# A change to a kernel

A Trainium2 kernel in Tile for eight cores. Each change is traced through the code before it is run; then its result is given, and at the end why.

## The inputs

From the reference program:

~~~python
kernel_name = 'mk_decoder_preln_d1_seqx_r4_874529'
~~~

The reference program's inputs, by name, type and shape, before any split over the cores:

~~~text
x: bfloat16 [2, 1024, 256]
ctx_1024: bfloat16 [2, 77, 256]
L0_attn_g1: bfloat16 [256]
L0_attn_Wq: bfloat16 [1024, 256]
L0_attn_Wkv: bfloat16 [128, 256]
L0_attn_Wout: bfloat16 [256, 1024]
L0_attn_g2: bfloat16 [256]
L0_xattn_W_q: bfloat16 [256, 256]
L0_xattn_b_q: bfloat16 [256]
L0_xattn_W_k: bfloat16 [256, 256]
L0_xattn_b_k: bfloat16 [256]
L0_xattn_W_v: bfloat16 [256, 256]
L0_xattn_b_v: bfloat16 [256]
L0_xattn_W_out: bfloat16 [256, 256]
L0_xattn_b_out: bfloat16 [256]
L0_ffn_w_router: bfloat16 [256, 4]
L0_ffn_w_v: bfloat16 [4, 256, 2048]
L0_ffn_w_proj: bfloat16 [4, 1024, 256]
~~~

## The kernel

This version passes the check below. Lines that stand in the diff are not repeated here, as marked.

~~~python
import math
import concourse.bass as bass
import concourse.tile as tile
from concourse import masks, mybir
A = mybir.AluOpType
AF = mybir.ActivationFunctionType
BF = mybir.dt.bfloat16
# ... lines 8 to 13 stand in the diff
    return ap.broadcast_to(sh)
def flat(ap):
    return ap.rearrange("p a b -> p (a b)")
def input_shard_spec():
    return {"x": ("core_a", None, None), "ctx_1024": ("core_a", None, None)}
def kernel(tc, ins, outs):
    nc = tc.nc
    out = outs[0]
    pid = nc.partition_id()
    j = nc.snap(pid % 4)
    x, ctx = ins["x"], ins["ctx_1024"]
    V, S, G, T = nc.vector, nc.scalar, nc.gpsimd, nc.tensor
    with tc.sbuf_pool(name="c", bufs=1) as c, tc.sbuf_pool(name="w", bufs=2) as w, \
            tc.psum_pool(name="ps", bufs=1) as ps:
        def bank(tag, dt=F32):
            n = 1024 if tag in "SV" else 512
            return ps.tile([128, n if dt == F32 else 2 * n], dt, name=tag, tag=tag, bufs=2 if tag == "S" else 1)
        S.preload_act_table_set("natural_log_exp_and_others")
        xo = c.tile([128, 2, 256], BF, name="xo")
        xk = c.tile([128, 8, 256], BF, name="xk")
        wq = c.tile([128, 8, 256], BF, name="wq")
        wkv = c.tile([128, 256], BF, name="wkv")
        g1 = c.tile([128, 2], BF, name="g1")
        xs = x[0].rearrange("(i j) d -> j i d", j=4)
        xsj = xs[bass.ds(j, 1)].rearrange("j (t p) d -> p (j t) d", p=128)
        xkv = x[0].rearrange("(k p) d -> p k d", p=128)
        sy = nc.sync
        wqv = ins["L0_attn_Wq"][:].rearrange("(m p) d -> p m d", p=128)
        nc.scalar.dma_start(out=xk[:, 0:4, :], in_=xkv[:, 0:4, :])
        nc.scalar.dma_start(out=wkv[:], in_=ins["L0_attn_Wkv"][:, :])
        nc.scalar.dma_start(out=wq[:, 0:4, :], in_=wqv[:, 0:4, :])
        sy.dma_start(out=xo[:], in_=xsj)
        sy.dma_start(out=g1[:], in_=ins["L0_attn_g1"][:].rearrange("(t p) -> p t", p=128))
        sy.dma_start(out=wq[:, 4:8, :], in_=wqv[:, 4:8, :])
        sy.dma_start(out=xk[:, 4:8, :], in_=xkv[:, 4:8, :])
        cx = c.tile([77, 256], BF, name="cx")
        sy.dma_start(out=cx[:], in_=ctx[0])
        wx = {}
        for n in ("k", "q", "v", "out"):
            wx[n] = c.tile([128, 2, 256], BF, name="wx" + n)
            sy.dma_start(out=wx[n][:], in_=ins["L0_xattn_W_" + n][:].rearrange("(t p) d -> p t d", p=128))
        wout = c.tile([128, 2, 1024], BF, name="wout")
        sy.dma_start(out=wout[:], in_=ins["L0_attn_Wout"][:].rearrange("(t p) d -> p t d", p=128))
        bq = c.tile([128, 2], BF, name="bq")
        sy.dma_start(out=bq[:], in_=ins["L0_xattn_b_q"][:].rearrange("(t p) -> p t", p=128))
        bk = c.tile([128, 2], BF, name="bk")
        sy.dma_start(out=bk[:], in_=ins["L0_xattn_b_k"][:].rearrange("(t p) -> p t", p=128))
        bvb = c.tile([77, 256], BF, name="bvb")
        sy.dma_start(out=bvb[:], in_=bc(ins["L0_xattn_b_v"][:].unsqueeze(0), 0, 77))
        g2b = c.tile([128, 256], BF, name="g2b")
        sy.dma_start(out=g2b[:], in_=bc(ins["L0_attn_g2"][:].unsqueeze(0), 0, 128))
        bob = c.tile([128, 256], BF, name="bob")
        sy.dma_start(out=bob[:], in_=bc(ins["L0_xattn_b_out"][:].unsqueeze(0), 0, 128))
        wr = c.tile([128, 2, 4], BF, name="wr")
        sy.dma_start(out=wr[:], in_=ins["L0_ffn_w_router"][:].rearrange("(t p) e -> p t e", p=128))
        wv, wp = [], []
        for e in range(4):
            t_ = c.tile([128, 2, 2048], BF, name=f"wv{e}")
            sy.dma_start(out=t_[:], in_=ins["L0_ffn_w_v"][e].rearrange("(t p) h -> p t h", p=128))
            wv.append(t_)
            t_ = c.tile([128, 8, 256], BF, name=f"wp{e}")
            sy.dma_start(out=t_[:], in_=ins["L0_ffn_w_proj"][e].rearrange("(t p) h -> p t h", p=128))
            wp.append(t_)
        zz = c.tile([128, 512], BF, name="zz")
        V.memset(zz[:], 0.0)
        def idle(dst, n, cols=256):
            for _ in range(n):
                T.matmul(dst[:, 0:cols], lhsT=zz[:, 0:128], rhs=zz[:, 0:cols], start=True, stop=True)
        idle(bank("Y"), 6, 512)
        ident = c.tile([128, 128], BF, name="ident")
        masks.make_identity(nc, ident[:])
        epsb = c.tile([128, 1], F32, name="epsb")
        G.memset(epsb[:], EPS)
        eps2 = c.tile([128, 1], F32, name="eps2")
        G.memset(eps2[:], EPS * EPS)
        mhalf = c.tile([128, 1], F32, name="mhalf")
        G.memset(mhalf[:], -0.5)
        ln4 = c.tile([128, 1], F32, name="ln4")
        G.memset(ln4[:], math.log(4.0))
        tiny = c.tile([128, 1], F32, name="tiny")
        G.memset(tiny[:], 1e-37)
        sel = c.tile([128, 2], BF, name="sel")
        G.memset(sel[:], 0.0)
        G.memset(sel[0:64, 0:1], 1.0)
        G.memset(sel[64:128, 1:2], 1.0)
        E16 = c.tile([16, 1024], BF, name="E16")
        G.memset(E16[:], 1.0)
        G.affine_select(out=E16[:], in_=E16[:], pattern=[[1, 1024]], compare_op=A.is_ge, fill=0.0, base=0, channel_multiplier=-64)
        G.affine_select(out=E16[:], in_=E16[:], pattern=[[-1, 1024]], compare_op=A.is_ge, fill=0.0, base=63, channel_multiplier=64)
        B2 = c.tile([128, 128], BF, name="B2")
        G.memset(B2[:], 0.0)
        G.memset(B2[0:64, 0:64], 1.0)
        G.memset(B2[64:128, 64:128], 1.0)
        vaug = c.tile([128, 8, 65], BF, name="vaug")
        G.memset(vaug[:, :, 64:65], 1.0)
        jt = c.tile([128, 32], F32, name="jt")
        G.iota(jt[:], pattern=[[4, 32]], base=0, channel_multiplier=-1, allow_small_or_imprecise_dtypes=True)
        bm = c.tile([128, 8], BF, name="bm")
        G.memset(bm[:], 1.0)
        G.affine_select(out=bm[:], in_=bm[:], pattern=[[-16, 8]], compare_op=A.is_ge, fill=0.0, base=0, channel_multiplier=1)
        G.affine_select(out=bm[:], in_=bm[:], pattern=[[16, 8]], compare_op=A.is_ge, fill=0.0, base=15, channel_multiplier=-1)
        iota4 = c.tile([128, 4], F32, name="iota4")
        G.iota(iota4[:], pattern=[[1, 4]], base=0, channel_multiplier=0, allow_small_or_imprecise_dtypes=True)
        mask = c.tile([128, 32], BF, name="mask")
        thr = c.tile([128, 4, 32], F32, name="thr")
        for jj in range(4):
            V.tensor_scalar(thr[:, jj, :], jt[:], float(jj), 0.0, A.add, A.is_ge)
        V.tensor_copy(mask[:], flat(thr[:, bass.ds(j, 1), :]))
        ptiles = {}
        for d in range(4):
            ptiles[d] = [c.tile([128, 8, 128], BF, name=f"P{d}_{b}") for b in range(4 if d == 0 else 2)]
            for t_ in ptiles[d]:
                if d:
                    G.memset(t_[:, :, 0:32 * d], 0.0)
        lg = []
        for t in range(2):
            t_ = c.tile([128, 8], F32, name=f"lg{t}")
            G.memset(t_[:], -3.0e38)
            lg.append(t_)
        def stats(src_, mv):
            st = w.tile([128, 6], F32, name="st", bufs=4)
            V.bn_stats(st[:], src_)
            V.bn_aggr(mv, st[:])
        def rstd(dst, var):
            ve = w.tile([128, 1], F32, name="ve")
            V.tensor_scalar(ve[:], var, EPS, None, A.add)
            G.tensor_tensor(dst, ve[:], mhalf[:], A.pow)
        def cp(eng, d, s_):
            if eng is S:
                S.copy(d, s_)
            else:
                eng.tensor_copy(d, s_)
        mv = c.tile([128, 10, 2], F32, name="mv")
        rx = c.tile([128, 10], F32, name="rx")
        g1f = c.tile([128, 2], F32, name="g1f")
        xnT = c.tile([128, 2, 1024], BF, name="xnT")
        xoT = c.tile([128, 2, 256], BF, name="xoT")
        wkvT = c.tile([128, 2, 128], BF, name="wkvT")
        wqT = c.tile([128, 2, 1024], BF, name="wqT")
        khT = c.tile([128, 1024], BF, name="khT")
        rk = c.tile([128, 8], F32, name="rk")
        qh = c.tile([128, 8, 256], BF, name="qh")
        woutT = c.tile([128, 8, 256], BF, name="woutT")
        def src(i):
            return xo[:, i, :] if i < 2 else xk[:, i - 2, :]
# ... lines 159 to 252 stand in the diff
                    m = mh * 4 + m_
                    T.matmul(pr[:, m_ * 128:(m_ + 1) * 128], lhsT=E16[:, m * 128:(m + 1) * 128],
# ... lines 255 to 325 stand in the diff
                for i_, n in enumerate(a_):
                    for t in range(2):
                        for o in range(2):
# ... lines 329 to 339 stand in the diff
                            T.matmul(pk[:, o * 77:(o + 1) * 77], lhsT=wT["k"][:, t, o * 128:(o + 1) * 128], rhs=ctxT[:, t, :],
                                     start=(o == 0 and t == 0), stop=True, skip_group_check=True)
                    for t in range(2):
                        T.matmul(pk[0:77, 256:512], lhsT=ctxT[:, t, :], rhs=wT["v"][:, t, :], start=False, stop=(t == 1),
                                 skip_group_check=True)
                    k2 = c.tile([128, 2, 77], BF, name="k2")
                    for o in range(2):
                        V.tensor_scalar(k2[:, o, :], pk[:, o * 77:(o + 1) * 77], bk[:, o:o + 1], None, A.add)
                    G.memset(v2a[:, :, 16:17], 1.0)
                    V.tensor_tensor(v2a[:, :, 0:16], pk[0:77, 256:512].rearrange("p (h d) -> p h d", d=16),
# ... lines 350 to 390 stand in the diff
            V.scalar_tensor_tensor(t1[:], po[:, 0:256], mvv[:, 0:1], g2b[:], A.subtract, A.mult)
            r = w.tile([128, 1], F32, name="rr")
# ... lines 393 to 402 stand in the diff
                    T.matmul(pq[:, o * 128:(o + 1) * 128], lhsT=wT["q"][:, tt, o * 128:(o + 1) * 128], rhs=xnT2[:, tt, :],
                             start=(o == 0 and tt == 0), stop=True, skip_group_check=True)
# ... lines 405 to 410 stand in the diff
                sp = bank("YC"[i_ % 2] if t == 0 else "V")
                for h_ in range(g):
                    h = i_ * g + h_
# ... lines 414 to 419 stand in the diff
                         skip_group_check=True)
            pvv = pv[:, 0:272].rearrange("p (h d) -> p h d", d=17)
            rl = w.tile([128, 16], F32, name="rl2")
# ... lines 423 to 438 stand in the diff
            V.tensor_copy(lg[t][:, 0:4], pl[:, 0:4])
            mx = w.tile([128, 8], F32, name="mx")
            V.max(mx[:], lg[t][:])
            ix = w.tile([128, 8], mybir.dt.uint32, name="ix")
            V.max_index(ix[:], mx[:], lg[t][:])
# ... lines 444 to 454 stand in the diff
                        for n_ in range(4):
                            col = half * 1024 + (u * 4 + n_) * 128
                            for tt in range(2):
# ... lines 458 to 463 stand in the diff
                        th = w.tile([128, 512], BF, name="th")
                        S.activation(th[:], pg[:, 0:512], AF.Tanh, scale=0.5)
                        vb = w.tile([128, 512], BF, name="vb")
                        S.copy(vb[:], pg[:, 512:1024])
                        V.scalar_tensor_tensor(sg[:], th[:], 1.0, pg[:, 0:512], A.add, A.mult)
                        for hf in range(2):
                            hs = slice(hf * 256, hf * 256 + 256)
                            G.tensor_tensor(hv[:, hs], vb[:, hs], sg[:, hs], A.mult)
# ... lines 472 to 494 stand in the diff
            cc.remote_dma_broadcast_einops(every[:], flat(y[:]), remote_sem=recv, repeat="R p f -> S p R f")
            cc.wait_inc(recv, 16, acquire=[every[:]])
        ov = out[:].rearrange("b (t p j) d -> p b j t d", t=2, p=128, j=4)
        for b in range(2):
            for jj in range(4):
                nc.sync.dma_start(out=ov[:, b, jj], in_=every[:, b * 4 + jj, :].rearrange("p (t d) -> p t d", t=2))
~~~

## The check

Each version is built for the chip and then run in the instruction-level simulator with its race detector on. The run must end, and the outputs must be finite and agree with the reference within bounds. A version can fail by a data race, a semaphore race, a deadlock, NaN or inf, wrong values, a read of memory that it has not written, or a refusal by the build. The simulator fills memory that was never written with NaN and refuses most reads of bytes that still belong to an earlier tile. Tile gives a tile its slot at its first write; tiles of one tag take their slots in the order in which the code first writes them, while other ready work may be reordered; a deadlock over slots is found when the kernel is built.

## Change 1, to the kernel above

~~~diff
--- before.py
+++ after.py
@@ -8,6 +8,7 @@
 F32 = mybir.dt.float32
 X = mybir.AxisListType.X
 EPS = 1e-5
+ORDERED = {mybir.EngineType.PE, mybir.EngineType.Activation}
 def bc(ap, axis, n):
     sh = list(ap.shape)
     sh[axis] = n
@@ -159,94 +160,116 @@
         def ln_stats(grp):
             for i in grp:
                 stats(src(i), mv[:, i, :])
-        def ln_group(grp, tag, eng):
+        def ln_r(grp):
             lo, hi = grp[0], grp[-1] + 1
             S.activation(rx[:, lo:hi], mv[:, lo:hi, 1], AF.Ln, bias=eps2[:], scale=1.0 + EPS)
             S.activation(rx[:, lo:hi], rx[:, lo:hi], AF.Exp, scale=-0.5)
+        def ln_x(grp):
+            xs_ = []
+            for i in grp:
+                xn = w.tile([128, 256], BF, name="xn", bufs=6)
+                V.tensor_scalar(xn[:], src(i), mv[:, i, 0:1], rx[:, i:i + 1], A.subtract, A.mult)
+                xs_.append(xn)
+            return xs_
+        def ln_t(grp, xs_, tag, eng):
+            lo, hi = grp[0], grp[-1] + 1
             pt = bank(tag, BF)
             n_ = len(grp) * 128
             for k_, i in enumerate(grp):
-                xn = w.tile([128, 256], BF, name="xn", bufs=4)
-                V.tensor_scalar(xn[:], src(i), mv[:, i, 0:1], rx[:, i:i + 1], A.subtract, A.mult)
                 for t in range(2):
                     o = t * n_ + k_ * 128
-                    T.transpose(pt[:, o:o + 128], xn[:, t * 128:(t + 1) * 128], ident[:])
+                    T.transpose(pt[:, o:o + 128], xs_[k_][:, t * 128:(t + 1) * 128], ident[:])
             d = xoT[:, :, lo * 128:hi * 128] if lo < 2 else xnT[:, :, (lo - 2) * 128:(hi - 2) * 128]
             cp(eng, d, pt[:, 0:2 * n_].rearrange("p (t q) -> p t q", t=2))
-        def kv_group(grp, tv, tk, first):
-            pk = bank(tv)[:, 0:512]
-            for n_ in range(4):
-                kb = grp * 4 + n_
+        def wq_tr(mh, tag):
+            pw = bank(tag, BF)
+            for t in range(2):
+                for m_ in range(4):
+                    f = t * 512 + m_ * 128
+                    T.transpose(pw[:, f:f + 128], wq[:, mh * 4 + m_, t * 128:(t + 1) * 128], ident[:])
+            return pw
+        def wq_ev(mh, t, pw, eng):
+            d, s_ = wqT[:, t, mh * 512:(mh + 1) * 512], pw[:, t * 512:(t + 1) * 512]
+            if eng is S:
+                S.activation(d, s_, AF.Copy, scale=g1f[:, t:t + 1])
+            else:
+                V.tensor_scalar(d, s_, g1f[:, t:t + 1], None, A.mult)
+        def kv_mm(k0, pk):
+            for n_ in range(2):
                 for t in range(2):
-                    T.matmul(pk[:, n_ * 128:(n_ + 1) * 128], lhsT=xnT[:, t, kb * 128:(kb + 1) * 128], rhs=wkvT[:, t, :],
-                             start=(n_ == 0 and t == 0), stop=True, skip_group_check=True)
-            pkv = pk.rearrange("p (n two d) -> p n two d", n=4, two=2)
-            sq = w.tile([128, 4, 64], F32, name="sq")
-            kh = w.tile([128, 4, 2, 64], BF, name="kh")
-            rg = rk[:, grp * 4:grp * 4 + 4]
-            if first:
-                S.activation(sq[:], pkv[:, :, 0, :], AF.Square)
-            else:
-                V.tensor_copy(kh[:, :, 0, :], pkv[:, :, 0, :])
-                V.tensor_copy(vaug[:, grp * 4:grp * 4 + 4, 0:64], pkv[:, :, 1, :])
-                G.tensor_tensor(sq[:], kh[:, :, 0, :], kh[:, :, 0, :], A.mult)
+                    T.matmul(pk[:, n_ * 128:(n_ + 1) * 128], lhsT=xnT[:, t, (k0 + n_) * 128:(k0 + n_ + 1) * 128],
+                             rhs=wkvT[:, t, :], start=(n_ == 0 and t == 0), stop=True, skip_group_check=True)
+        def kv_ss(k0, pk):
+            pkv = pk[:, 0:256].rearrange("p (n two d) -> p n two d", n=2, two=2)
+            rg = rk[:, k0:k0 + 2]
+            sq = w.tile([128, 2, 64], F32, name="sq")
+            S.activation(sq[:], pkv[:, :, 0, :], AF.Square)
             V.tensor_reduce(rg, sq[:], X, A.add)
             V.tensor_scalar(rg, rg, 1e-24, None, A.max)
+        def kv_r(k0):
+            rg = rk[:, k0:k0 + 2]
             S.activation(rg, rg, AF.Ln)
             S.activation(rg, rg, AF.Exp, scale=-0.5, bias=ln4[:])
-            if first:
-                for dup in range(2):
-                    V.tensor_tensor(kh[:, :, dup, :], pkv[:, :, 0, :], bc(rg.unsqueeze(2), 2, 64), A.mult)
-                S.copy(vaug[:, grp * 4:grp * 4 + 4, 0:64], pkv[:, :, 1, :])
-            else:
-                G.tensor_tensor(kh[:, :, 1, :], kh[:, :, 0, :], bc(rg.unsqueeze(2), 2, 64), A.mult)
-                G.tensor_copy(kh[:, :, 0, :], kh[:, :, 1, :])
-            pt = bank(tk, BF)
-            for n_ in range(4):
+        def kv_h(k0, pk, on_act):
+            pkv = pk[:, 0:256].rearrange("p (n two d) -> p n two d", n=2, two=2)
+            kh = w.tile([128, 2, 2, 64], BF, name="kh")
+            for dup in range(2):
+                V.tensor_tensor(kh[:, :, dup, :], pkv[:, :, 0, :], bc(rk[:, k0:k0 + 2].unsqueeze(2), 2, 64), A.mult)
+            cp(S if on_act else V, vaug[:, k0:k0 + 2, 0:64], pkv[:, :, 1, :])
+            return kh
+        def kv_t(k0, kh, tag, eng):
+            pt = bank(tag, BF)
+            for n_ in range(2):
                 T.transpose(pt[:, n_ * 128:(n_ + 1) * 128], flat(kh[:, n_]), ident[:])
-            cp(S if first else V, khT[:, grp * 512:(grp + 1) * 512], pt[:, 0:512])
-        def q_half(t, mh, tq, ssb):
-            tok = slice(t * 128, (t + 1) * 128)
-            pq = bank(tq)
+            cp(eng, khT[:, k0 * 128:(k0 + 2) * 128], pt[:, 0:256])
+        def q_mm(t, mh, pq):
             for m_ in range(4):
                 m = mh * 4 + m_
                 for tt in range(2):
                     T.matmul(pq[:, m_ * 128:(m_ + 1) * 128], lhsT=wqT[:, tt, m * 128:(m + 1) * 128],
-                             rhs=xoT[:, tt, tok], start=(tt == 0 and m_ == 0), stop=True, skip_group_check=True)
+                             rhs=xoT[:, tt, t * 128:(t + 1) * 128], start=(tt == 0 and m_ == 0), stop=True,
+                             skip_group_check=True)
+        def q_sq(pq):
             sq2 = w.tile([128, 512], BF, name="sq2")
-            S.activation(sq2[:], pq[:, 0:512], AF.Square)
+            S.activation(sq2[:], pq, AF.Square)
+            return sq2
+        def q_r(ssb, sq2):
             T.matmul(ssb, lhsT=B2[:], rhs=sq2[:], start=True, stop=True)
             rq = w.tile([128, 512], F32, name="rq")
             S.activation(rq[:], ssb, AF.Ln, bias=tiny[:])
             S.activation(rq[:], rq[:], AF.Exp, scale=-0.5, bias=ln4[:])
-            V.scalar_tensor_tensor(qh[:, mh * 4:mh * 4 + 4, tok], rq[:].rearrange("p (m q) -> p m q", m=4), 6.4e13,
-                                   pq[:, 0:512].rearrange("p (m q) -> p m q", m=4), A.min, A.mult)
+            return rq
+        def q_h(t, mh, pq, rq):
+            V.scalar_tensor_tensor(qh[:, mh * 4:mh * 4 + 4, t * 128:(t + 1) * 128],
+                                   rq[:].rearrange("p (m q) -> p m q", m=4), 6.4e13,
+                                   pq.rearrange("p (m q) -> p m q", m=4), A.min, A.mult)
         def q_late():
             tok = slice(128, 256)
             qr = w.tile([128, 8, 128], BF, name="qr")
             ss = w.tile([128, 16], F32, name="ssq")
+            sq2 = []
             for mh in range(2):
                 pq = bank("CY"[mh])
-                for m_ in range(4):
-                    m = mh * 4 + m_
-                    for tt in range(2):
-                        T.matmul(pq[:, m_ * 128:(m_ + 1) * 128], lhsT=wqT[:, tt, m * 128:(m + 1) * 128],
-                                 rhs=xoT[:, tt, tok], start=(tt == 0 and m_ == 0), stop=True, skip_group_check=True)
+                q_mm(1, mh, pq)
                 V.tensor_copy(flat(qr[:, mh * 4:mh * 4 + 4, :]), pq[:])
-                sq2 = w.tile([128, 4, 128], BF, name="sq2")
-                G.tensor_tensor(sq2[:], qr[:, mh * 4:mh * 4 + 4, :], qr[:, mh * 4:mh * 4 + 4, :], A.mult)
-                pss = bank("CY"[mh])
-                for m_ in range(4):
-                    T.matmul(pss[:, 2 * m_:2 * m_ + 2], lhsT=sq2[:, m_, :], rhs=sel[:], start=(m_ == 0), stop=True,
-                             skip_group_check=True)
-                V.tensor_scalar(ss[:, mh * 8:mh * 8 + 8], pss[:, 0:8], 1e-24 / 256.0, None, A.max)
+                sq2.append(w.tile([128, 4, 128], BF, name="sq2"))
+                V.tensor_tensor(sq2[mh][:], qr[:, mh * 4:mh * 4 + 4, :], qr[:, mh * 4:mh * 4 + 4, :], A.mult)
+                yield
+            pss = bank("C")
+            for m in range(8):
+                T.matmul(pss[:, 2 * m:2 * m + 2], lhsT=sq2[m // 4][:, m % 4, :], rhs=sel[:], start=(m == 0), stop=True,
+                         skip_group_check=True)
+            V.tensor_scalar(ss[:], pss[:, 0:16], 1e-24 / 256.0, None, A.max)
+            yield
             S.activation(ss[:], ss[:], AF.Ln)
             rqb = w.tile([128, 16], BF, name="rqb")
             S.activation(rqb[:], ss[:], AF.Exp, scale=-0.5, bias=ln4[:])
+            yield
             prt = bank("C", BF)
             T.transpose(prt[0:16, 0:128], rqb[:], ident[:])
             rT = w.tile([16, 128], BF, name="rT")
             V.tensor_copy(rT[:], prt[0:16, 0:128])
+            yield
             for mh in range(2):
                 pr = bank("CY"[mh])
                 for m_ in range(4):
@@ -255,71 +278,97 @@
                              rhs=rT[:], start=(m_ == 0), stop=True, skip_group_check=True)
                 V.tensor_tensor(qh[:, mh * 4:mh * 4 + 4, tok], pr[:].rearrange("p (m q) -> p m q", m=4),
                                 qr[:, mh * 4:mh * 4 + 4, :], A.mult)
-        ln_stats((2, 3, 4, 5))
-        ln_stats((0,))
-        ln_group((0,), "C", S)
-        V.tensor_copy(g1f[:], g1[:])
-        pw = bank("Y", BF)
-        for t in range(2):
-            T.transpose(pw[:, t * 128:(t + 1) * 128], wkv[:, t * 128:(t + 1) * 128], ident[:])
-        for t in range(2):
-            V.tensor_scalar(wkvT[:, t, :], pw[:, t * 128:(t + 1) * 128], g1f[:, t:t + 1], None, A.mult)
-        ln_group((2, 3, 4, 5), "S", S)
-        pw = bank("V", BF)
-        for mh in range(2):
-            for t in range(2):
-                f = (mh * 2 + t) * 512
-                for m_ in range(4):
-                    T.transpose(pw[:, f + m_ * 128:f + (m_ + 1) * 128], wq[:, mh * 4 + m_, t * 128:(t + 1) * 128], ident[:])
-                if t == 0:
-                    S.activation(wqT[:, t, mh * 512:(mh + 1) * 512], pw[:, f:f + 512], AF.Copy, scale=g1f[:, t:t + 1])
-                else:
-                    V.tensor_scalar(wqT[:, t, mh * 512:(mh + 1) * 512], pw[:, f:f + 512], g1f[:, t:t + 1], None, A.mult)
-        idle(bank("Y"), 8)
-        kv_group(0, "S", "C", True)
-        ssb = bank("V")
-        for mh in range(2):
-            q_half(0, mh, "S", ssb[:, mh * 512:(mh + 1) * 512])
-        idle(bank("Y"), 8)
+            yield
+        def k_late():
+            for k0 in (4, 6):
+                grp = (k0 + 2, k0 + 3)
+                ln_t(grp, xlate[k0], "C", V)
+                yield
+                pk = bank("Y")
+                kv_mm(k0, pk)
+                kv_ss(k0, pk)
+                yield
+                kv_r(k0)
+                kh = kv_h(k0, pk, False)
+                yield
+                kv_t(k0, kh, "C", V)
+                yield
         cnt = {0: 0, 1: 0, 2: 0, 3: 0}
+        ons = [c.tile([128, 16, 64], BF, name=f"on{t}") for t in range(2)]
         def attention(t):
-            on = c.tile([128, 16, 64], BF, name=f"on{t}")
-            for mh in range(2):
-                pv = bank("V")
-                kbs = list(range(4 * t, 4 * t + 4)) + list(range(4 * t))
-                for kb in kbs:
-                    d = max(kb - 4 * t, 0)
-                    lo = 32 * d
-                    n_ = 128 - lo
-                    sp = bank("S")
-                    idle(sp, 1)
+            on = ons[t]
+            diag = list(range(4 * t, 4 * t + 4))
+            kbs = diag if t == 0 else [0, 1, 2] + diag + [3]
+            steps = [(mh, kb) for mh in range(2) for kb in kbs]
+            st = {}
+            pvs = {}
+            def sc(i):
+                mh, kb = steps[i]
+                lo = 32 * max(kb - 4 * t, 0)
+                n_ = 128 - lo
+                sp = bank("S")
+                for par in range(2):
+                    T.matmul(sp[:, par * 512:par * 512 + 4 * n_].rearrange("p (m q) -> p m q", m=4),
+                             lhsT=khT[par * 64:par * 64 + 64, kb * 128:(kb + 1) * 128],
+                             rhs=qh[par * 64:par * 64 + 64, mh * 4:mh * 4 + 4, t * 128 + lo:t * 128 + 128],
+                             start=True, stop=True)
+                st[i] = sp
+            def ex(i):
+                mh, kb = steps[i]
+                d = max(kb - 4 * t, 0)
+                lo = 32 * d
+                sp = st[i]
+                P = ptiles[d][cnt[d] % len(ptiles[d])]
+                cnt[d] += 1
+                sv = sp[:].rearrange("p (a f) -> p a f", a=2)[:, :, 0:4 * (128 - lo)]
+                S.activation(P[:, :, lo:128], sv if d == 0 else sv.rearrange("p a (m q) -> p a m q", m=4), AF.Exp)
+                if kb >= 4 * t:
+                    G.tensor_tensor(P[:, :, lo:lo + 32], P[:, :, lo:lo + 32], bc(mask[:].unsqueeze(1), 1, 8), A.mult)
+                st[i] = P
+            def pvm(i):
+                mh, kb = steps[i]
+                if kb == kbs[0]:
+                    pvs[mh] = bank("V")
+                pv, P = pvs[mh], st.pop(i)
+                for s_ in range(8):
+                    o = (s_ // 4) * 512 + (s_ % 4) * 65
+                    T.matmul(pv[:, o:o + 65], lhsT=P[:, s_, :], rhs=vaug[:, kb, :],
+                             start=(kb == kbs[0] and s_ % 4 == 0), stop=(kb == kbs[-1]), skip_group_check=True)
+                if kb == kbs[-1]:
+                    pvv = pv[:].rearrange("p (a f) -> p a f", a=2)[:, :, 0:260].rearrange("p a (m d) -> p a m d", m=4)
+                    rl = w.tile([128, 2, 4], F32, name="rl")
+                    V.reciprocal(rl[:], pvv[:, :, :, 64])
+                    onv = on[:].rearrange("p (m a) d -> p a m d", a=2)
                     for par in range(2):
-                        T.matmul(sp[:, par * 512:par * 512 + 4 * n_].rearrange("p (m q) -> p m q", m=4),
-                                 lhsT=khT[par * 64:par * 64 + 64, kb * 128:(kb + 1) * 128],
-                                 rhs=qh[par * 64:par * 64 + 64, mh * 4:mh * 4 + 4, t * 128 + lo:t * 128 + 128],
-                                 start=True, stop=True)
-                    P = ptiles[d][cnt[d] % len(ptiles[d])]
-                    cnt[d] += 1
-                    sv = sp[:].rearrange("p (a f) -> p a f", a=2)[:, :, 0:4 * n_]
-                    S.activation(P[:, :, lo:128], sv if d == 0 else sv.rearrange("p a (m q) -> p a m q", m=4), AF.Exp)
-                    if kb >= 4 * t:
-                        G.tensor_tensor(P[:, :, lo:lo + 32], P[:, :, lo:lo + 32], bc(mask[:].unsqueeze(1), 1, 8), A.mult)
-                    for s_ in range(8):
-                        o = (s_ // 4) * 512 + (s_ % 4) * 65
-                        T.matmul(pv[:, o:o + 65], lhsT=P[:, s_, :], rhs=vaug[:, kb, :],
-                                 start=(kb == kbs[0] and s_ % 4 == 0), stop=(kb == kbs[-1]), skip_group_check=True)
-                pvv = pv[:].rearrange("p (a f) -> p a f", a=2)[:, :, 0:260].rearrange("p a (m d) -> p a m d", m=4)
-                rl = w.tile([128, 2, 4], F32, name="rl")
-                V.reciprocal(rl[:], pvv[:, :, :, 64])
-                onv = on[:].rearrange("p (m a) d -> p a m d", a=2)
-                for par in range(2):
-                    V.tensor_tensor(onv[:, par, mh * 4:mh * 4 + 4, :], pvv[:, par, :, 0:64],
-                                    bc(rl[:, par].unsqueeze(2), 2, 64), A.mult)
-            return on
+                        V.tensor_tensor(onv[:, par, mh * 4:mh * 4 + 4, :], pvv[:, par, :, 0:64],
+                                        bc(rl[:, par].unsqueeze(2), 2, 64), A.mult)
+            n = len(steps)
+            lag = 2
+            sc(0)
+            for i in range(n):
+                ex(i)
+                if i + 1 < n:
+                    sc(i + 1)
+                yield
+                if i >= lag:
+                    pvm(i - lag)
+                yield
+            for i in range(n - lag, n):
+                pvm(i)
+                yield
         ctxT = c.tile([128, 2, 77], BF, name="ctxT")
         kz = c.tile([128, 2, 8, 77], BF, name="kz")
         v2a = c.tile([77, 16, 17], BF, name="v2a")
         wT = {n: c.tile([128, 2, 256], BF, name="wT" + n) for n in ("k", "v", "q", "out")}
+        def wout_prep():
+            for h_ in range(2):
+                pt = bank("Y", BF)
+                for k_ in range(4):
+                    for t in range(2):
+                        f = (k_ * 2 + t) * 128
+                        T.transpose(pt[:, f:f + 128], wout[:, t, (h_ * 4 + k_) * 128:(h_ * 4 + k_ + 1) * 128], ident[:])
+                V.tensor_copy(flat(woutT[:, h_ * 4:h_ * 4 + 4, :]), pt[:])
+                yield
         def xprep():
             for a_ in ("k", "v"), ("q", "out"):
                 pt = bank("Y", BF)
@@ -329,11 +378,13 @@
                             f = ((i_ * 2 + t) * 2 + o) * 128
                             T.transpose(pt[:, f:f + 128], wx[n][:, o, t * 128:(t + 1) * 128], ident[:])
                     V.tensor_copy(flat(wT[n][:]), pt[:, i_ * 512:(i_ + 1) * 512])
+                yield
                 if a_[0] == "k":
                     pt = bank("Y", BF)
                     for t in range(2):
                         T.transpose(pt[:, t * 128:t * 128 + 77], cx[:, t * 128:(t + 1) * 128], ident[:77, :77])
                     V.tensor_copy(ctxT[:], pt[:, 0:256].rearrange("p (t k) -> p t k", k=128)[:, :, 0:77])
+                    yield
                     pk = bank("Y")
                     for o in range(2):
                         for t in range(2):
@@ -350,41 +401,45 @@
                                     bvb[:].rearrange("p (h d) -> p h d", d=16), A.add)
                     for o in range(2):
                         G.tensor_tensor(kz[:, o], bc(k2[:, o, :].unsqueeze(1), 1, 8), bc(bm[:].unsqueeze(2), 2, 77), A.mult)
-            for h_ in range(2):
-                pt = bank("Y", BF)
-                for k_ in range(4):
-                    for t in range(2):
-                        f = (k_ * 2 + t) * 128
-                        T.transpose(pt[:, f:f + 128], wout[:, t, (h_ * 4 + k_) * 128:(h_ * 4 + k_ + 1) * 128], ident[:])
-                V.tensor_copy(flat(woutT[:, h_ * 4:h_ * 4 + 4, :]), pt[:])
-        def ln_T(xsrc, dst):
+                    yield
+        def ln_T(xsrc, dst, wait):
             mvv = w.tile([128, 2], F32, name="mvv")
             stats(xsrc, mvv[:])
             r = w.tile([128, 1], F32, name="rr")
             rstd(r[:], mvv[:, 1:2])
             xn = w.tile([128, 256], BF, name="xn2")
             V.tensor_scalar(xn[:], xsrc, mvv[:, 0:1], r[:], A.subtract, A.mult)
+            for _ in range(wait):
+                yield
             pt = bank("C", BF)
             for t in range(2):
                 T.transpose(pt[:, t * 128:(t + 1) * 128], xn[:, t * 128:(t + 1) * 128], ident[:])
             V.tensor_copy(dst, pt[:, 0:256].rearrange("p (t q) -> p t q", t=2))
+            yield
         x2 = c.tile([128, 2, 256], F32, name="x2")
         xnT3 = c.tile([128, 2, 2, 128], BF, name="xnT3")
         ohs = [c.tile([128, 4], F32, name=f"oh{t}") for t in range(2)]
-        def chain(t, on):
+        def chain(t):
+            on = ons[t]
             oT = w.tile([128, 8, 128], BF, name="oT")
             po = None
-            for mh in range(2):
+            def otr(mh):
                 pt = bank("CV"[mh], BF)
                 for k_ in range(4):
                     kt = mh * 4 + k_
                     T.transpose(pt[:, k_ * 128:(k_ + 1) * 128], flat(on[:, 2 * kt:2 * kt + 2, :]), ident[:])
                 V.tensor_copy(flat(oT[:, mh * 4:mh * 4 + 4, :]), pt[:, 0:512])
-                if mh == 0:
-                    po = bank("C")
+            def omm(mh):
                 for k_ in range(4):
                     kt = mh * 4 + k_
                     T.matmul(po[:, 0:256], lhsT=oT[:, kt, :], rhs=woutT[:, kt, :], start=(kt == 0), stop=(kt == 7))
+            otr(0)
+            yield
+            otr(1)
+            po = bank("C")
+            omm(0)
+            yield
+            omm(1)
             mvv = w.tile([128, 2], F32, name="mvv")
             stats(po[:, 0:256], mvv[:])
             t1 = w.tile([128, 256], F32, name="t1")
@@ -393,10 +448,12 @@
             rstd(r[:], mvv[:, 1:2])
             x1 = w.tile([128, 256], F32, name="x1")
             V.scalar_tensor_tensor(x1[:], t1[:], r[:], xo[:, t, :], A.mult, A.add)
+            for _ in range(2):
+                yield
+            xnT2 = w.tile([128, 2, 128], BF, name="xnT2")
+            yield from ln_T(x1[:], xnT2[:], 3)
             x1b = w.tile([128, 256], F32, name="x1b")
             G.tensor_tensor(x1b[:], x1[:], bob[:], A.add)
-            xnT2 = w.tile([128, 2, 128], BF, name="xnT2")
-            ln_T(x1[:], xnT2[:])
             pq = bank("C")
             for o in range(2):
                 for tt in range(2):
@@ -405,6 +462,7 @@
             q2T = w.tile([128, 2, 128], BF, name="q2T")
             for o in range(2):
                 V.tensor_scalar(q2T[:, o, :], pq[:, o * 128:(o + 1) * 128], bq[:, o:o + 1], None, A.add)
+            yield
             P2 = w.tile([77, 16, 128], BF, name="P2")
             g = 4 if t == 0 else 8
             for i_ in range(16 // g):
@@ -414,6 +472,7 @@
                     T.matmul(sp[0:77, h_ * 128:(h_ + 1) * 128], lhsT=kz[:, h // 8, h % 8, :], rhs=q2T[:, h // 8, :],
                              start=(h_ % 4 == 0), stop=True, skip_group_check=True)
                 S.activation(flat(P2[:, i_ * g:i_ * g + g, :]), sp[0:77, 0:g * 128], AF.Exp, scale=0.25)
+                yield
             pv = bank("YC"[t])
             for h in range(16):
                 T.matmul(pv[:, h * 17:(h + 1) * 17], lhsT=P2[:, h, :], rhs=v2a[:, h, :], start=(h == 0), stop=True,
@@ -423,16 +482,18 @@
             V.reciprocal(rl[:], pvv[:, :, 16])
             o2 = w.tile([128, 16, 16], BF, name="o2")
             V.tensor_tensor(o2[:], pvv[:, :, 0:16], bc(rl[:].unsqueeze(2), 2, 16), A.mult)
+            yield
             o2T = w.tile([128, 2, 128], BF, name="o2T")
             pt = bank("C", BF)
             for q in range(2):
                 T.transpose(pt[:, q * 128:(q + 1) * 128], flat(o2[:, 8 * q:8 * q + 8, :]), ident[:])
             V.tensor_copy(flat(o2T[:]), pt[:, 0:256])
+            yield
             px = bank("C")
             for q in range(2):
                 T.matmul(px[:, 0:256], lhsT=o2T[:, q, :], rhs=wT["out"][:, q, :], start=(q == 0), stop=(q == 1))
             V.tensor_tensor(x2[:, t, :], px[:, 0:256], x1b[:], A.add)
-            ln_T(x2[:, t, :], xnT3[:, t])
+            yield from ln_T(x2[:, t, :], xnT3[:, t], 3)
             pl = bank("C")
             for tt in range(2):
                 T.matmul(pl[:, 0:4], lhsT=xnT3[:, t, tt, :], rhs=wr[:, tt, :], start=(tt == 0), stop=(tt == 1))
@@ -444,11 +505,20 @@
             ixf = w.tile([128, 1], F32, name="ixf")
             V.tensor_copy(ixf[:], ix[:, 0:1])
             V.tensor_scalar(ohs[t][:], iota4[:], ixf[:], 0.5 if t == 0 else 1.0, A.is_equal, A.mult)
+            yield
         y = c.tile([128, 2, 256], BF, name="y")
         def moe(t):
             tags = "SS" if t == 0 else "SSV"
+            hTs = {}
+            def ymm(e):
+                py = bank("Y")
+                hT = hTs.pop(e)
+                for k in range(8):
+                    T.matmul(py[:, 0:256], lhsT=hT[:, k, :], rhs=wp[e][:, k, :], start=(k == 0), stop=(k == 7))
+                V.scalar_tensor_tensor(y[:, t, :] if e == 3 else x2[:, t, :], py[:, 0:256], ohs[t][:, e:e + 1], x2[:, t, :],
+                                       A.mult, A.add)
             for e in range(4):
-                hT = w.tile([128, 8, 128], BF, name="hT", bufs=3)
+                hT = hTs[e] = w.tile([128, 8, 128], BF, name="hT", bufs=3)
                 for u in range(2):
                     pg = bank(tags[(2 * e + u) % len(tags)])
                     for half in range(2):
@@ -458,6 +528,9 @@
                                 T.matmul(pg[:, half * 512 + n_ * 128:half * 512 + (n_ + 1) * 128],
                                          lhsT=wv[e][:, tt, col:col + 128], rhs=xnT3[:, t, tt, :],
                                          start=(n_ == 0 and tt == 0), stop=True, skip_group_check=True)
+                            if n_ == 1:
+                                yield
+                        yield
                     hv = flat(hT[:, u * 4:u * 4 + 4, :])
                     sg = w.tile([128, 512], BF, name="sg")
                     if t == 0:
@@ -472,23 +545,100 @@
                     else:
                         S.activation(sg[:], pg[:, 0:512], AF.Silu)
                         V.tensor_tensor(hv, pg[:, 512:1024], sg[:], A.mult)
-                py = bank("Y")
-                for k in range(8):
-                    T.matmul(py[:, 0:256], lhsT=hT[:, k, :], rhs=wp[e][:, k, :], start=(k == 0), stop=(k == 7))
-                V.scalar_tensor_tensor(y[:, t, :] if e == 3 else x2[:, t, :], py[:, 0:256], ohs[t][:, e:e + 1], x2[:, t, :],
-                                       A.mult, A.add)
-        on0 = attention(0)
-        ln_stats((1, 6, 7, 8, 9))
-        ln_group((1,), "C", V)
-        ln_group((6, 7, 8, 9), "Y", V)
-        kv_group(1, "C", "Y", False)
-        q_late()
-        xprep()
-        chain(0, on0)
-        on1 = attention(1)
-        chain(1, on1)
-        moe(0)
-        moe(1)
+                    if u == 1 and e >= 1:
+                        ymm(e - 1)
+                        yield
+            yield
+            ymm(3)
+        def seq(*gs):
+            for g_ in gs:
+                yield from g_
+        def step(g_):
+            return next(g_, 0) is None
+        def run(g_):
+            while step(g_):
+                pass
+        with tc.manual_schedule(engines=ORDERED):
+            K01, K23, Q0 = (2, 3), (4, 5), (0,)
+            ln_stats(K01)
+            ln_r(K01)
+            pw = bank("Y", BF)
+            for t in range(2):
+                T.transpose(pw[:, t * 128:(t + 1) * 128], wkv[:, t * 128:(t + 1) * 128], ident[:])
+            V.tensor_copy(g1f[:], g1[:])
+            for t in range(2):
+                V.tensor_scalar(wkvT[:, t, :], pw[:, t * 128:(t + 1) * 128], g1f[:, t:t + 1], None, A.mult)
+            ln_stats(Q0)
+            ln_r(Q0)
+            xa = ln_x(K01)
+            ln_stats(K23)
+            xb = ln_x(Q0)
+            pw0 = wq_tr(0, "V")
+            ln_t(K01, xa, "S", S)
+            ln_t(Q0, xb, "C", S)
+            ln_r(K23)
+            wq_ev(0, 0, pw0, S)
+            wq_ev(0, 1, pw0, V)
+            xa = ln_x(K23)
+            pk = bank("Y")
+            kv_mm(0, pk)
+            kv_ss(0, pk)
+            ln_t(K23, xa, "S", S)
+            pw1 = wq_tr(1, "S")
+            kv_r(0)
+            kh0 = kv_h(0, pk, True)
+            pq = bank("S")
+            q_mm(0, 0, pq)
+            s0 = q_sq(pq[:, 0:512])
+            kv_t(0, kh0, "C", S)
+            ssb = bank("V")
+            wq_ev(1, 0, pw1, S)
+            wq_ev(1, 1, pw1, V)
+            r0 = q_r(ssb[:, 0:512], s0)
+            q_mm(0, 1, pq[:, 512:1024])
+            s1 = q_sq(pq[:, 512:1024])
+            q_h(0, 0, pq[:, 0:512], r0)
+            pk = bank("Y")
+            kv_mm(2, pk)
+            kv_ss(2, pk)
+            r1 = q_r(ssb[:, 512:1024], s1)
+            kv_r(2)
+            q_h(0, 1, pq[:, 512:1024], r1)
+            kh1 = kv_h(2, pk, False)
+            kv_t(2, kh1, "C", V)
+            ln_stats((1,))
+            ln_r((1,))
+            xb = ln_x((1,))
+            ln_t((1,), xb, "C", V)
+            xlate = {}
+            def x_late():
+                ln_stats((6, 7))
+                yield
+                ln_stats((8, 9))
+                ln_r((6, 7, 8, 9))
+                yield
+                xlate[4] = ln_x((6, 7))
+                xlate[6] = ln_x((8, 9))
+                yield
+            late = seq(q_late(), x_late(), k_late(), wout_prep(), xprep())
+            att = attention(0)
+            while step(att):
+                step(late)
+            c0 = chain(0)
+            att = attention(1)
+            while step(att):
+                if step(late):
+                    step(late)
+                step(c0)
+            run(late)
+            c1 = chain(1)
+            while step(c0):
+                step(c1)
+            m0 = moe(0)
+            while step(m0):
+                step(c1)
+            run(c1)
+            run(moe(1))
         every = c.tile([128, 8, 512], BF, name="every")
         with tc.collective(replica_groups=[list(range(8))], shared_outs=[every[:]], sems=1) as cc:
             (recv,) = cc.sems
~~~

### Trace

1. Hunks in order.
- `ORDERED` names PE and Activation.
- `ln_group` splits into `ln_r`, `ln_x` (tag "xn", bufs 4 to 6) and `ln_t`. `wq_tr` and `wq_ev` are new. `kv_group` becomes `kv_mm/kv_ss/kv_r/kv_h/kv_t` on two key blocks. `q_half` becomes `q_mm/q_sq/q_r/q_h`. `q_late` becomes a generator with one `pss` of 16 columns.
- The straight preamble goes, `k_late` arrives, and `attention` becomes a generator with `sc/ex/pvm`, lag 2 and a new key order for t=1. `idle(sp, 1)` goes.
- `wout_prep` leaves `xprep`; `ln_T`, `chain` and `moe` yield; `ymm` is delayed by one expert.
- The driver runs inside `tc.manual_schedule(engines=ORDERED)`.

2. PSUM space. Tag S is 1024 fp32 twice, 4 banks; V is 2, C is 1, Y is 1. The sum is 8, the count the Trainium skill's PSUM page gives. SBUF: "xn" adds 2 x 512 B; `sq` and `kh` each lose 512 B in each of two slots, so the total falls by 1 KiB.

3. Could an in-order PE block on a slot whose release lies later in its own stream? Preamble S tiles in order: #1 `ln_t(K01)`, #2 `ln_t(K23)`, #3 `pw1`, #4 `pq`. #3 takes #1's slot, read by the `cp` inside `ln_t(K01)`, earlier on ACT. #4 takes #2's slot, read by the `cp` of `ln_t(K23)`, also earlier. V: `pw0` is read by `wq_ev(0, 0)` and `wq_ev(0, 1)`, both before `ssb = bank("V")` is written. Y: `pw` (wkv) is drained by the two `wkvT` writes before `kv_mm(0, pk)`; that `pk` is drained by `kv_h(0, pk, True)` before the second one is written. C: `ln_t(Q0)`, `kv_t(0)`, `kv_t(2)`, `ln_t((1,))` each evict inside the call. No preamble write waits on a later PE or ACT instruction.

4. Are preamble operands written first? `kv_mm(0)` reads xnT columns 0:256; `ln_t((2,3))` writes `(lo - 2) * 128` = 0 to 256. `kv_mm(2)` reads 256:512, from grp (4,5). `q_mm(0, 0)` reads wqT m=0..3, from `wq_ev(0, *)`; `q_mm(0, 1)` reads m=4..7 after `wq_ev(1, 1, pw1, V)`. xoT 0:128 comes from `ln_t(Q0)`. `g1f` is copied before `wkvT`. All precede.

5. Does `pq` holding two halves break accumulation? Half 0 is bank 0 and half 1, `pq[:, 512:1024]`, is bank 1 of the slot. `start=(tt == 0 and m_ == 0)` clears one bank only, by the Trainium skill's PSUM page, so half 0, which `q_h(0, 0)` still reads, is untouched. Columns 128.. then find clear bits, overwrite at tt=0 and add at tt=1. The two halves of `ssb` fall on separate banks likewise.

6. ACT and VectorE both read one bank of `pw1` (2 x 512 bf16 = 2 KiB). Do they collide? Tile keeps a same-bank pair of two engines within one tensor in sequence, so that is time lost only.

7. Shapes in the kv pieces. `pkv` is [128,2,2,64] over 256 columns. `kv_h` has one PSUM input and one SBUF input, within the one-PSUM-input rule. `flat(kh[:, n_])` is [128,128]; khT gets columns k0*128 to (k0+2)*128. With k0 = 0, 2, 4, 6, all 1024 columns and all 8 `vaug` blocks are filled.

8. Does `late` reach the last khT write before attention(1) reads it? attention(0) has n=8, so 16 + 2 = 18 yields and 18 late steps. `q_late` yields 2+1+1+1+1 = 6; `x_late` 3 (9); `k_late` 2 x 4 = 8 (17); `wout_prep` 2 (19); `xprep` 3+1 = 4 (23). Step 17 includes `kv_t(6)`, step 18 the first half of woutT. qh for t=1 ends at step 6. Hence `sc` of attention(1) sees every key block already written. `xlate[4]` and `xlate[6]` are set at step 9, before `k_late` starts.

9. attention(1) against `chain(0)`. Pass 1: late 19 and 20, c0 does `otr(0)` in C. Pass 2: late 21 and 22 (Y), c0 does `otr(1)` in V, then `po = bank("C")` and `omm(0)`. attention(1) first takes V in `pvm(0)`, inside att step 6, so V is drained long before. Pass 3: late 23, then `omm(1)`; only Y and S were touched between the two `omm` calls, so `po` stays safe in C.

10. c0's "YC" score tiles come at passes 10 to 13, after late is exhausted at pass 3, so Y is free. att has 34 yields and c0 about 20, so c0 ends inside the loop; `while step(c0)` then runs no body, which harms nothing.

11. Score slots: iteration i issues `ex(i)` then `sc(i + 1)`, whose slot held i-1, already read by `ex(i - 1)`. Removing `idle(sp, 1)` leaves no unwritten read: `sv` takes 0:4*(128-lo) of each half, exactly what the two matmuls write. The two row tiles go to different banks.

12. Can `ex` overwrite a P that `pvm` has yet to read? For t=1 the d=0 steps are 0,1,2,3,7,8,9,10,11,15 over four buffers: 0 to 7, 1 to 8, 2 to 9, 3 to 10, 7 to 11, 8 to 15. `pvm(7)` is issued at i=9, before `ex(11)`. d=1,2,3 recur 8 steps apart over two buffers. Nothing is overwritten early.

13. New order [0,1,2,4,5,6,7,3]: the first block is kb=0, full width, and starts both pv banks at s_=0 and s_=4; kb=3 last has d=0 and no mask since 3 < 4. Sums are order-independent up to rounding. pv for mh=1 is first written in `pvm(8)`, after `pvm(7)` emitted its eviction.

14. `moe(0)` with `chain(1)`: moe uses S and Y ("SS" and `ymm`); chain(1) uses C and V ("CV", "V", `"YC"[1]`). Disjoint tags, so no cross hold. `moe(1)` takes V only after `run(c1)`. hT: e and e-1 live, 3 slots. `ymm` keeps order 0..3, and e==3 writes `y`, after the final yield.

15. SBUF tags under interleaving. "xn": 2+1+2 = 5 live against 6; the late four reuse released slots. "sq2": two live in `q_late` against bufs=2, s0 and s1 having been read in `q_r`. `x1` stays live through `ln_T` until `x1b`; one chain at a time, 2 slots. No cycle appears.

16. `pss`: column 2*m with `sq2[m // 4][:, m % 4, :]` matches the old mh*8 + 2*m_; it uses 16 columns with one start at m=0. `ss` keeps its layout for the transpose and E16.

17. Weighing: how `manual_schedule` treats unlisted engines is the residual risk. The riskiest access is attention(1)'s read of khT for kb 4 to 7, closed by the 18 late steps of attention(0) against the 17 that end `k_late`. Next is `po` held in C across a yield, closed by pass 3 using only Y and S before `omm(1)`. No fault is found; the forecast is that it passes.

Verdict before the run: it passes the check (chance of passing: 84 in 100).

### Result

The version passed the check.

## Why change 1 passed

A near version was refused by the build:

~~~text
AssertionError: tensor_tensor: in0 and in1 cannot both be in PSUM; an instruction reads at most one non-scalar input from PSUM (copy one to SBUF first)
~~~

From that version to this one:

~~~diff
--- before.py
+++ after.py
@@ -200,12 +200,9 @@
                     T.matmul(pk[:, n_ * 128:(n_ + 1) * 128], lhsT=xnT[:, t, (k0 + n_) * 128:(k0 + n_ + 1) * 128],
                              rhs=wkvT[:, t, :], start=(n_ == 0 and t == 0), stop=True, skip_group_check=True)
-        def kv_ss(k0, pk, on_act):
+        def kv_ss(k0, pk):
             pkv = pk[:, 0:256].rearrange("p (n two d) -> p n two d", n=2, two=2)
             rg = rk[:, k0:k0 + 2]
             sq = w.tile([128, 2, 64], F32, name="sq")
-            if on_act:
-                S.activation(sq[:], pkv[:, :, 0, :], AF.Square)
-            else:
-                V.tensor_tensor(sq[:], pkv[:, :, 0, :], pkv[:, :, 0, :], A.mult)
+            S.activation(sq[:], pkv[:, :, 0, :], AF.Square)
             V.tensor_reduce(rg, sq[:], X, A.add)
             V.tensor_scalar(rg, rg, 1e-24, None, A.max)
@@ -290,5 +287,5 @@
                 pk = bank("Y")
                 kv_mm(k0, pk)
-                kv_ss(k0, pk, False)
+                kv_ss(k0, pk)
                 yield
                 kv_r(k0)
@@ -586,5 +583,5 @@
             pk = bank("Y")
             kv_mm(0, pk)
-            kv_ss(0, pk, True)
+            kv_ss(0, pk)
             ln_t(K23, xa, "S", S)
             pw1 = wq_tr(1, "S")
@@ -604,5 +601,5 @@
             pk = bank("Y")
             kv_mm(2, pk)
-            kv_ss(2, pk, False)
+            kv_ss(2, pk)
             r1 = q_r(ssb[:, 512:1024], s1)
             kv_r(2)
~~~

The most fragile place is the sum of squares in `kv_ss`, where the key half `pkv[:, :, 0, :]` still lies in PSUM. This version has only `S.activation(sq[:], pkv[:, :, 0, :], AF.Square)`, one PSUM input read by ScalarE into the SBUF tile `sq`.

The near version kept a second arm, `V.tensor_tensor(sq[:], pkv[:, :, 0, :], pkv[:, :, 0, :], A.mult)`. The calls `kv_ss(2, pk, False)` and `kv_ss(k0, pk, False)` took it, and both inputs were PSUM. The message, `in0 and in1 cannot both be in PSUM`, fits that line; it names no line, but this is the only instruction that the two versions do not share.

The deciding rule comes from the message, and the Trainium skill's PSUM page agrees: a VectorE instruction takes at most one tensor input from PSUM, and a second is read as zeros with no error. On the chip that arm would then likely have given zero squares (not run).

Two of the other VectorE products on fresh PSUM data show the rule kept. `kv_h` multiplies `pkv` by `rk`, and `q_h` combines `rq` with `pq`; `rk` and `rq` are SBUF tiles. The generator order holds as well: `k_late` ends at late step 17, and attention(0) drives 18.

The trace in hindsight. The forecast was right. Step 8 decided the ordering risk, and its counts recompute: 6, 9, 17, 19 and 23 late steps against 18 yields.

Step 7 applied the one-PSUM-input rule, but to `kv_h` alone. The square in `kv_ss`, where the near version failed, was never examined.

Step 15 is false in "2+1+2 = 5 live against 6". In program order `ln_t(K01, xa, "S", S)` and `ln_t(Q0, xb, "C", S)` come before the second `xa = ln_x(K23)`, so 3 are needed at once there, and 4 in `x_late`. Six slots still suffice.

Step 17 left open how `manual_schedule` treats unlisted engines; the pass settles that for this check, not for the chip.

To carry over. When an elementwise square or product of a matmul result is moved between engines, count its PSUM tensor inputs: VectorE may take one, so a tile in PSUM cannot be multiplied by itself there, while a ScalarE Square reads it once.
